# Start-up and slot reordering: PE warm-up matmuls, early Exp table use, ACT-side weight split, deferred weight splits and batch norm, and a new order of scores, k projection and attention pieces

A Trainium2 kernel in raw Bass, reviewed for correctness before it was run.

## The reference

~~~python
import numpy as np
import jax
import jax.numpy as jnp
def _softmax(x, axis=-1):
    return jax.nn.softmax(x, axis=axis)
def _gelu(x):
    return jax.nn.gelu(x, approximate=True)
def _silu(x):
    return jax.nn.silu(x)
def _sigmoid(x):
    return jax.nn.sigmoid(x)
def _layernorm(x, axis=-1, eps=1e-05):
    m = jnp.mean(x, axis=axis, keepdims=True)
    v = jnp.var(x, axis=axis, keepdims=True)
    return (x - m) / jnp.sqrt(v + eps)
def _scatter_add(tgt, idx, src, axis=0):
    return tgt.at[idx].add(src)
def _segment_sum(src, seg, n):
    return jax.ops.segment_sum(src, seg, n)
kernel_name = 'mk_xattn_seq_d2_seqx_r4_2575f5'
def setup_inputs(seed: int=0):
    np.random.seed(seed)
    _w = jnp.asarray
    def _rec_inputs():
        import jax
        import jax.numpy as jnp
        _rk = jax.random.key(seed)
        x = -0.000125 + 0.9999 * jax.random.normal(jax.random.fold_in(_rk, 1), (16, 256, 512), jnp.float32)
        _lenS = 256 - jax.random.randint(jax.random.fold_in(_rk, 7), (16,), 0, max(1, 256 // 4) + 1, jnp.int32)
        _lenS2 = 256 - jax.random.randint(jax.random.fold_in(_rk, 8), (16,), 0, max(1, 256 // 4) + 1, jnp.int32)
        _ctx_2048P = jax.random.normal(jax.random.fold_in(_rk, 11), (16, 16, 512), jnp.float32)
        _ctx_2048c = jax.random.dirichlet(jax.random.fold_in(_rk, 511), 0.3 * jnp.ones((16,), jnp.float32), (16, 256))
        _ctx_2048t = jnp.einsum('bsk,bkd->bsd', _ctx_2048c, _ctx_2048P)
        _ctx_2048t = _ctx_2048t * jax.lax.rsqrt(jnp.mean(jnp.square(_ctx_2048t)) + 1e-12) * 0.953939
        ctx_2048 = -1.52775e-05 + 0.999936 * (_ctx_2048t + 0.3 * jax.random.normal(jax.random.fold_in(_rk, 611), (16, 256, 512), jnp.float32))
        return (x, ctx_2048)
    x, ctx_2048 = _rec_inputs()
    def _L0_xattn_setup():
        import jax, jax.numpy as jnp
        import numpy as np
        B, C, CI, N = (16, 256, 128, 512)
        EPS = 1e-05
        def _conv1x1(w, b, x):
            return jnp.einsum('oc,bcn->bon', w, x) + b[None, :, None]
        key = jax.random.key(seed)
        ks = jax.random.split(key, 14)
        s = 0.02
        return {'x': jax.random.normal(ks[0], (B, C, N), jnp.float32), 'x_2': jax.random.normal(ks[1], (B, C, N), jnp.float32), 'theta_w': jax.random.normal(ks[2], (CI, C), jnp.float32) * s, 'theta_b': jax.random.normal(ks[3], (CI,), jnp.float32) * s, 'phi_w': jax.random.normal(ks[4], (CI, C), jnp.float32) * s, 'phi_b': jax.random.normal(ks[5], (CI,), jnp.float32) * s, 'g_w': jax.random.normal(ks[6], (CI, C), jnp.float32) * s, 'g_b': jax.random.normal(ks[7], (CI,), jnp.float32) * s, 'w_w': jax.random.normal(ks[8], (C, CI), jnp.float32) * s, 'w_b': jax.random.normal(ks[9], (C,), jnp.float32) * s, 'bn_gamma': jax.random.normal(ks[10], (C,), jnp.float32), 'bn_beta': jax.random.normal(ks[11], (C,), jnp.float32), 'bn_mean': jax.random.normal(ks[12], (C,), jnp.float32), 'bn_var': jax.random.uniform(ks[13], (C,), jnp.float32, 0.5, 1.5)}
    _L0_xattn_all = _L0_xattn_setup()
    _L0_xattn_in = {k: v for k, v in _L0_xattn_all.items() if k in ('theta_w', 'theta_b', 'phi_w', 'phi_b', 'g_w', 'g_b', 'w_w', 'w_b', 'bn_gamma', 'bn_beta', 'bn_mean', 'bn_var')}
    del _L0_xattn_all
    def _L1_xattn_setup():
        import jax, jax.numpy as jnp
        import numpy as np
        B, C1, C2, N = (8, 256, 256, 512)
        D = C2 // 8
        key = jax.random.key(seed)
        ks = jax.random.split(key, 8)
        s1 = 1.0 / np.sqrt(C1)
        s2 = 1.0 / np.sqrt(C2)
        return {'x1': jax.random.normal(ks[0], (B, C1, N), jnp.float32), 'x2': jax.random.normal(ks[1], (B, C2, N), jnp.float32), 'Wq': jax.random.uniform(ks[2], (D, C1), jnp.float32, -s1, s1), 'bq': jax.random.uniform(ks[3], (D,), jnp.float32, -s1, s1), 'Wk': jax.random.uniform(ks[4], (D, C2), jnp.float32, -s2, s2), 'bk': jax.random.uniform(ks[5], (D,), jnp.float32, -s2, s2), 'Wv': jax.random.uniform(ks[6], (C1, C2), jnp.float32, -s2, s2), 'bv': jax.random.uniform(ks[7], (C1,), jnp.float32, -s2, s2)}
    _L1_xattn_all = _L1_xattn_setup()
    _L1_xattn_in = {k: v for k, v in _L1_xattn_all.items() if k in ('Wq', 'bq', 'Wk', 'bk', 'Wv', 'bv')}
    del _L1_xattn_all
    return {'x': x, 'ctx_2048': ctx_2048, 'L0_xattn_theta_w': _L0_xattn_in['theta_w'], 'L0_xattn_theta_b': _L0_xattn_in['theta_b'], 'L0_xattn_phi_w': _L0_xattn_in['phi_w'], 'L0_xattn_phi_b': _L0_xattn_in['phi_b'], 'L0_xattn_g_w': _L0_xattn_in['g_w'], 'L0_xattn_g_b': _L0_xattn_in['g_b'], 'L0_xattn_w_w': _L0_xattn_in['w_w'], 'L0_xattn_w_b': _L0_xattn_in['w_b'], 'L0_xattn_bn_gamma': _L0_xattn_in['bn_gamma'], 'L0_xattn_bn_beta': _L0_xattn_in['bn_beta'], 'L0_xattn_bn_mean': _L0_xattn_in['bn_mean'], 'L0_xattn_bn_var': _L0_xattn_in['bn_var'], 'L1_xattn_Wq': _L1_xattn_in['Wq'], 'L1_xattn_bq': _L1_xattn_in['bq'], 'L1_xattn_Wk': _L1_xattn_in['Wk'], 'L1_xattn_bk': _L1_xattn_in['bk'], 'L1_xattn_Wv': _L1_xattn_in['Wv'], 'L1_xattn_bv': _L1_xattn_in['bv']}
def reference(x, ctx_2048, L0_xattn_theta_w, L0_xattn_theta_b, L0_xattn_phi_w, L0_xattn_phi_b, L0_xattn_g_w, L0_xattn_g_b, L0_xattn_w_w, L0_xattn_w_b, L0_xattn_bn_gamma, L0_xattn_bn_beta, L0_xattn_bn_mean, L0_xattn_bn_var, L1_xattn_Wq, L1_xattn_bq, L1_xattn_Wk, L1_xattn_bk, L1_xattn_Wv, L1_xattn_bv):
    import jax
    import jax.numpy as jnp
    def _L0_xattn_ref(x, x_2, theta_w, theta_b, phi_w, phi_b, g_w, g_b, w_w, w_b, bn_gamma, bn_beta, bn_mean, bn_var):
        import jax, jax.numpy as jnp
        import numpy as np
        B, C, CI, N = (16, 256, 128, 512)
        EPS = 1e-05
        def _conv1x1(w, b, x):
            return jnp.einsum('oc,bcn->bon', w, x) + b[None, :, None]
        g_x = _conv1x1(g_w, g_b, x_2).transpose(0, 2, 1)
        theta_x = _conv1x1(theta_w, theta_b, x).transpose(0, 2, 1)
        phi_x = _conv1x1(phi_w, phi_b, x_2)
        W = jnp.einsum('bnc,bcm->bnm', theta_x, phi_x) / phi_x.shape[-1]
        y = jnp.einsum('bnm,bmc->bnc', W, g_x).transpose(0, 2, 1)
        wy = _conv1x1(w_w, w_b, y)
        inv_std = jax.lax.rsqrt(bn_var + EPS)
        wy = bn_gamma[None, :, None] * (wy - bn_mean[None, :, None]) * inv_std[None, :, None] + bn_beta[None, :, None]
        return wy + x
    def _L1_xattn_ref(x1, x2, Wq, bq, Wk, bk, Wv, bv):
        import jax, jax.numpy as jnp
        import numpy as np
        B, C1, C2, N = (8, 256, 256, 512)
        D = C2 // 8
        q = jnp.einsum('bcn,dc->bnd', x1, Wq) + bq
        k = jnp.einsum('bcn,dc->bdn', x2, Wk) + bk[:, None]
        v = jnp.einsum('bcn,dc->bdn', x2, Wv) + bv[:, None]
        attn = jax.nn.softmax(jnp.einsum('bnd,bdm->bnm', q, k), axis=2)
        attn_out = jnp.einsum('bcm,bnm->bcn', v, attn)
        return attn_out + x1
    x = _L0_xattn_ref(x, ctx_2048, L0_xattn_theta_w, L0_xattn_theta_b, L0_xattn_phi_w, L0_xattn_phi_b, L0_xattn_g_w, L0_xattn_g_b, L0_xattn_w_w, L0_xattn_w_b, L0_xattn_bn_gamma, L0_xattn_bn_beta, L0_xattn_bn_mean, L0_xattn_bn_var)
    x = _L1_xattn_ref(x, ctx_2048, L1_xattn_Wq, L1_xattn_bq, L1_xattn_Wk, L1_xattn_bk, L1_xattn_Wv, L1_xattn_bv)
    return x
_drawn_inputs = setup_inputs
def setup_inputs(seed=0):
    import zlib
    import numpy as np
    out = dict(_drawn_inputs(seed))
    spreads = {}
    factors = {'L0_xattn_theta_w': 3.266,
     'L0_xattn_theta_b': 8.0,
     'L0_xattn_phi_w': 3.147,
     'L0_xattn_phi_b': 8.0,
     'L0_xattn_g_w': 3.456,
     'L0_xattn_g_b': 8.0,
     'L0_xattn_w_w': 3.179,
     'L0_xattn_w_b': 4.075,
     'L1_xattn_bk': 64.0,
     'L1_xattn_bv': 2.824,
     'L1_xattn_bq': 7.213}
    for name, (base, spread) in spreads.items():
        noise = np.random.default_rng([zlib.crc32(name.encode()), seed]).standard_normal(out[name].shape)
        drawn = base * np.exp(spread * noise) if base else spread * noise
        out[name] = jnp.asarray(drawn.astype(out[name].dtype))
    for name, factor in factors.items():
        out[name] = (out[name] * factor).astype(out[name].dtype)
    return out
~~~

## The kernel before

This version passed the check below.

~~~python
from collections import namedtuple
from contextlib import ExitStack
import concourse.bass as bass
from concourse import mybir
P = 128
F32 = mybir.dt.float32
F32R = mybir.dt.float32r
ALU = mybir.AluOpType
ACT = mybir.ActivationFunctionType
AX_X = mybir.AxisListType.X
EPS = 1e-5
COL_THETA_B, COL_BQ, COL_BK, COL_BV, COL_WB, COL_GAMMA, COL_BETA, COL_MEAN, COL_VAR = 0, 1, 2, 3, 5, 7, 9, 11, 13
COLS = 15
class Batch(namedtuple("Batch", "pair parity")):
    def number(self):
        return self.pair * 2 + self.parity
    def plus(self, n):
        both = self.parity + n
        return Batch(self.pair + both // 2, both % 2)
def count(batch, per_batch, done):
    return batch.number() * per_batch + done
def xattn_kernel(nc, x, ctx, w_pgv, w_pack_a, w_pack_b, CI, D, out):
    B, C, N = x.shape
    A_COLS, B_COLS = w_pack_a.shape[1], w_pack_b.shape[1]
    CK, NT, REP = C // P, N // P, P // D
    PG = 2 * CI
    assert CI == P and N == 512 and PG + C == 512 and REP == NT and B % 2 == 0
    x_rows = x.rearrange("b (k p) n -> b p k n", p=P)
    ctx_rows = ctx.rearrange("b (k p) n -> b p k n", p=P)
    out_rows = out.rearrange("b (k p) n -> b k p n", p=P)
    with ExitStack() as stack:
        def sb(name, shape, dt=F32):
            return stack.enter_context(nc.sbuf_tensor(name, shape, dt))
        def ps(name):
            return stack.enter_context(nc.psum_tensor(name, [P, 512], F32))
        def sem(name):
            return stack.enter_context(nc.semaphore(name))
        s_ps = [ps(f"s_ps{j}") for j in range(NT)]
        pv_ps = [ps(f"pv_ps{c}") for c in range(CK)]
        ring_ps = [ps(f"ring_ps{r}") for r in range(2)]
        k_ps = pv_ps[0]
        q_ps, q_st_ps = s_ps[2], s_ps[3]
        RING = ["pgv0", "pgv1", "pgv2", "pgv3", "theta", "mt", "t1", "wy0", "wy1"]
        def bank(batch, item):
            return ring_ps[(batch.parity * len(RING) + RING.index(item)) % 2]
        def pt_bank(i, last_batch):
            return [ring_ps[0], ring_ps[1], s_ps[0], s_ps[1]][i] if last_batch else s_ps[i]
        pack_a = sb("pack_a", [P, A_COLS])
        pack_b = sb("pack_b", [P, B_COLS])
        def views(pack, widths):
            ends = [sum(widths[:n + 1]) for n in range(len(widths))]
            return [pack[:, end - width:end] for end, width in zip(ends, widths)]
        wk, bpg, ident, vec = views(pack_a, (CK * P, PG, P, COLS))
        wtheta_raw, ww_raw, wq = views(pack_b, (CK * CI, CK * CI, CK * D))
        wk_raw, wq, wtheta_raw, ww_raw = (w.rearrange("p (k n) -> p k n", k=CK) for w in (wk, wq, wtheta_raw, ww_raw))
        pgv_raw = sb("pgv_raw", [P, CK, 512])
        pgv_wh = sb("pgv_wh", [P, CK, 512], F32R)
        pgv_wl = sb("pgv_wl", [P, CK, 512], F32R)
        wk_h = sb("wk_h", [P, CK, P], F32R)
        wk_l = sb("wk_l", [P, CK, P], F32R)
        wtheta_h = sb("wtheta_h", [P, CK, CI], F32R)
        wtheta_l = sb("wtheta_l", [P, CK, CI], F32R)
        ww_scaled = sb("ww_scaled", [P, CK, CI])
        ww = sb("ww", [P, C])
        stack_sel = {part: sb(f"sel_{part}", [P, NT, REP, D], F32R) for part in "hl"}
        STACK_GROUPS = {"h": (0, 2), "l": (1, 3)}
        K_LOW = slice(2 * D, 4 * D)
        bn = sb("bn", [P, 8, CK])
        bn_shift = sb("bn_shift", [P, CK])
        x_sb = [sb(f"x_sb{p}", [P, CK, N]) for p in range(2)]
        ctx_sb = [sb(f"ctx_sb{p}", [P, CK, N]) for p in range(2)]
        ctx_h = [sb(f"ctx_h{p}", [P, CK, N], F32R) for p in range(2)]
        ctx_l = [sb(f"ctx_l{p}", [P, CK, N], F32R) for p in range(2)]
        x_h = sb("x_h", [P, CK, N], F32R)
        x_l = sb("x_l", [P, CK, N], F32R)
        phig = sb("phig", [P, NT, PG])
        theta_h = sb("theta_h", [P, N], F32R)
        theta_l = sb("theta_l", [P, N], F32R)
        mt = sb("mt", [P, CI])
        t1_h = sb("t1_h", [P, C], F32R)
        t1_l = sb("t1_l", [P, C], F32R)
        x1 = [sb(f"x1_{p}", [P, CK, N]) for p in range(2)]
        v_h = [sb(f"v_h{p}", [P, NT, C], F32R) for p in range(2)]
        v_l = [sb(f"v_l{p}", [P, NT, C], F32R) for p in range(2)]
        q_h, q_l = sb("q_h", [P, P], F32R), sb("q_l", [P, P], F32R)
        k_st = [sb(f"k_st{p}", [P, N], F32R) for p in range(2)]
        q_st = sb("q_st", [P, N], F32R)
        negmax = sb("negmax", [P, NT])
        rowsum = sb("rowsum", [P, NT])
        rowinv = sb("rowinv", [P, NT])
        probs = sb("probs", [P, NT, N])
        pt_h = sb("pt_h", [P, NT, N], F32R)
        pt_l = sb("pt_l", [P, NT, N], F32R)
        out_sb = [sb(f"out_sb{p}", [P, CK, N]) for p in range(2)]
        pack_a_loaded, pack_b_loaded = sem("pack_a_loaded"), sem("pack_b_loaded")
        pgv_loaded = sem("pgv_loaded")
        ctx_loaded = [sem(f"ctx_loaded{p}") for p in range(2)]
        x_loaded = [sem(f"x_loaded{p}") for p in range(2)]
        stored = [sem(f"stored{p}") for p in range(2)]
        bn_steps, std_ready = sem("bn_steps"), sem("std_ready")
        ww_scaled_done, ww_ready, ww_saved = sem("ww_scaled_done"), sem("ww_ready"), sem("ww_saved")
        weights_split, sel_steps = sem("weights_split"), sem("sel_steps")
        SEL_STEPS = len(stack_sel) + REP
        ctx_h_done, ctx_l_done = sem("ctx_h_done"), sem("ctx_l_done")
        x_h_done, x_l_done = sem("x_h_done"), sem("x_l_done")
        k_ready, pgv_ready, theta_ready, mt_ready = sem("k_ready"), sem("pgv_ready"), sem("theta_ready"), sem("mt_ready")
        t1_ready, wy_ready, q_ready = sem("t1_ready"), sem("wy_ready"), sem("q_ready")
        q_st_ready = sem("q_st_ready")
        s_ready, pt_ready, pv_ready = sem("s_ready"), sem("pt_ready"), sem("pv_ready")
        kh_saved, vh_saved, thetah_saved, mt_saved = sem("kh_saved"), sem("vh_saved"), sem("thetah_saved"), sem("mt_saved")
        t1h_saved, qh_saved, exp_done, probs_done_act = sem("t1h_saved"), sem("qh_saved"), sem("exp_done"), sem("probs_done_act")
        q_st_saved = sem("q_st_saved")
        pth_saved = sem("pth_saved")
        pgv_saved, x1_saved, negmax_done, rowinv_done = sem("pgv_saved"), sem("x1_saved"), sem("negmax_done"), sem("rowinv_done")
        ptl_saved, out_saved, probs_done_dve = sem("ptl_saved"), sem("out_saved"), sem("probs_done_dve")
        kl_saved, ql_saved, thetal_saved, t1l_saved = sem("kl_saved"), sem("ql_saved"), sem("thetal_saved"), sem("t1l_saved")
        block = stack.enter_context(nc.Block())
        def run_slots(eng, slot):
            slot(Batch(-1, 1), True, False)
            slot(Batch(0, 0), True, True)
            slot(Batch(0, 1), True, True)
            with eng.Fori(1, B // 2 - 1) as pair:
                slot(Batch(pair, 0), True, True)
                slot(Batch(pair, 1), True, True)
            slot(Batch(B // 2 - 1, 0), True, True)
            slot(Batch(B // 2 - 1, 1), False, True)
        def is_at_least(batch, n):
            return batch.number() >= n if isinstance(batch.pair, int) else True
        def is_at_most(batch, n):
            return batch.number() <= n if isinstance(batch.pair, int) else n >= B - 3
        @block.sync
        def _(sp):
            sp.dma_start(ctx_sb[0][:], ctx_rows[0]).then_inc(ctx_loaded[0], 16)
            sp.dma_start(pgv_raw[:], w_pgv.rearrange("(k p) n -> p k n", p=P)).then_inc(pgv_loaded, 16)
            sp.dma_start(pack_a[:], w_pack_a).then_inc(pack_a_loaded, 16)
            sp.dma_start(x_sb[0][:], x_rows[0]).then_inc(x_loaded[0], 16)
            sp.dma_start(pack_b[:], w_pack_b).then_inc(pack_b_loaded, 16)
            sp.dma_start(ctx_sb[1][:], ctx_rows[1]).then_inc(ctx_loaded[1], 16)
            sp.dma_start(x_sb[1][:], x_rows[1]).then_inc(x_loaded[1], 16)
            def slot(b, layer0, layer1):
                if not layer1:
                    return
                n, p = b.number(), b.parity
                if is_at_most(b, B - 3):
                    sp.wait_ge(ctx_h_done, count(b, 1, 1))
                    sp.wait_ge(ctx_l_done, count(b, 1, 1))
                    sp.dma_start(ctx_sb[p][:], ctx_rows[n + 2]).then_inc(ctx_loaded[p], 16)
                    sp.wait_ge(x1_saved, count(b, CK, CK))
                    sp.dma_start(x_sb[p][:], x_rows[n + 2]).then_inc(x_loaded[p], 16)
                for c in range(CK):
                    sp.wait_ge(out_saved, count(b, CK, c + 1))
                    sp.dma_start(out_rows[n, c], out_sb[p][:, c, :]).then_inc(stored[p], 16)
            run_slots(sp, slot)
            for p in range(2):
                sp.wait_ge(stored[p], 16 * CK * (B // 2))
        @block.gpsimd
        def _(pool):
            def split_low(b):
                pool.wait_ge(ctx_h_done, count(b, 1, 1))
                nc.gpsimd.tensor_tensor(ctx_l[b.parity][:], ctx_sb[b.parity][:], ctx_h[b.parity][:].bitcast(F32),
                                        ALU.subtract).then_inc(ctx_l_done, 1)
            def split_x(a):
                pool.wait_ge(x_h_done, count(a, 1, 1))
                nc.gpsimd.tensor_tensor(x_l[:], x_sb[a.parity][:], x_h[:].bitcast(F32), ALU.subtract).then_inc(x_l_done, 1)
            for sel in stack_sel.values():
                nc.gpsimd.memset(sel[:].bitcast(mybir.dt.uint32), 0).then_inc(sel_steps, 1)
            pool.wait_ge(sel_steps, len(stack_sel))
            pool.wait_ge(pack_a_loaded, 16)
            for key, groups in STACK_GROUPS.items():
                for g in groups:
                    nc.gpsimd.tensor_copy(stack_sel[key][:, :, g, :],
                                          ident.rearrange("p (j d) -> p j d", j=NT)).then_inc(sel_steps, 1)
            split_x(Batch(0, 0))
            def slot(b, layer0, layer1):
                if is_at_most(b, B - 3):
                    split_low(b.plus(2))
                    split_x(b.plus(2))
            run_slots(pool, slot)
        @block.scalar
        def _(act):
            act.wait_ge(ctx_loaded[0], 16)
            nc.scalar.copy(ctx_h[0][:], ctx_sb[0][:]).then_inc(ctx_h_done, 1)
            act.wait_ge(pack_a_loaded, 16)
            act.wait_ge(bn_steps, 1)
            nc.scalar.activation(bn[:, 1, :], bn[:, 0, :], ACT.Sqrt).then_inc(std_ready, 1)
            def save_k_high(a):
                act.wait_ge(k_ready, count(a, 1, 1))
                nc.scalar.activation(k_st[a.parity][:], k_ps[:], ACT.Identity,
                                     bias=vec[:, COL_BK:COL_BK + 1]).then_inc(kh_saved, 1)
            def save_v_high(a, j):
                act.wait_ge(pgv_ready, count(a, NT, j + 1))
                nc.scalar.copy(v_h[a.parity][:, j, :], bank(a, f"pgv{j}")[:, PG:]).then_inc(vh_saved, 1)
            def exponential(b, j):
                act.wait_ge(negmax_done, count(b, NT, j + 1))
                nc.scalar.activation(probs[:, j, :], s_ps[j][:], ACT.Exp, bias=negmax[:, j:j + 1],
                                     accum_out=rowsum[:, j:j + 1]).then_inc(exp_done, 1)
            def normalise(b, j):
                act.wait_ge(rowinv_done, count(b, 2, 2))
                nc.scalar.activation(probs[:, j, :], probs[:, j, :], ACT.Copy,
                                     scale=rowinv[:, j:j + 1]).then_inc(probs_done_act, 1)
            def slot(b, layer0, layer1):
                a = b.plus(1)
                if layer0 and layer1:
                    save_k_high(a)
                if layer1:
                    exponential(b, 0)
                    exponential(b, 1)
                if layer0:
                    save_v_high(a, 0)
                if layer1:
                    exponential(b, 2)
                    exponential(b, 3)
                if layer0:
                    save_v_high(a, 1)
                if layer1 and layer0:
                    normalise(b, 2)
                if layer0:
                    save_v_high(a, 2)
                if layer0:
                    save_v_high(a, 3)
                if layer1 and layer0:
                    normalise(b, 3)
                if layer0:
                    act.wait_ge(theta_ready, count(a, 1, 1))
                    nc.scalar.activation(theta_h[:], bank(a, "theta")[:], ACT.Identity,
                                         bias=vec[:, COL_THETA_B:COL_THETA_B + 1]).then_inc(thetah_saved, 1)
                if layer1:
                    for i in range(NT):
                        act.wait_ge(pt_ready, count(b, NT, i + 1))
                        nc.scalar.copy(pt_h[:, i, :], pt_bank(i, not layer0)[:]).then_inc(pth_saved, 1)
                if layer0:
                    act.wait_ge(mt_ready, count(a, 1, 1))
                    nc.scalar.copy(mt[:], bank(a, "mt")[:, 0:CI]).then_inc(mt_saved, 1)
                    if not layer1:
                        save_k_high(a)
                    act.wait_ge(t1_ready, count(a, 1, 1))
                    nc.scalar.copy(t1_h[:], bank(a, "t1")[:, 0:C]).then_inc(t1h_saved, 1)
                    act.wait_ge(q_ready, count(a, 1, 1))
                    nc.scalar.activation(q_h[:], q_ps[:, 0:P], ACT.Identity,
                                         bias=vec[:, COL_BQ:COL_BQ + 1]).then_inc(qh_saved, 1)
                    act.wait_ge(q_st_ready, count(a, 1, 1))
                    nc.scalar.copy(q_st[:], q_st_ps[:]).then_inc(q_st_saved, 1)
            run_slots(act, slot)
        @block.vector
        def _(dve):
            def split_high(b):
                dve.wait_ge(ctx_loaded[b.parity], (b.pair + 1) * 16)
                nc.vector.tensor_copy(ctx_h[b.parity][:], ctx_sb[b.parity][:]).then_inc(ctx_h_done, 1)
            def split_x_high(a):
                dve.wait_ge(x_loaded[a.parity], (a.pair + 1) * 16)
                if is_at_least(a, 1):
                    dve.wait_ge(theta_ready, count(a.plus(-1), 1, 1))
                nc.vector.tensor_copy(x_h[:], x_sb[a.parity][:]).then_inc(x_h_done, 1)
            steps = [0]
            var, std, inv, sq, half, scale, diff, prod = (bn[:, k, :] for k in range(8))
            def step(instruction):
                steps[0] += 1
                instruction.then_inc(bn_steps, 1)
                dve.wait_ge(bn_steps, steps[0])
            def col(c):
                return vec[:, c:c + CK]
            dve.wait_ge(ctx_h_done, 1)
            nc.vector.tensor_tensor(ctx_l[0][:], ctx_sb[0][:], ctx_h[0][:].bitcast(F32), ALU.subtract).then_inc(ctx_l_done, 1)
            dve.wait_ge(pack_a_loaded, 16)
            step(nc.vector.tensor_scalar(var, col(COL_VAR), EPS, None, ALU.add))
            dve.wait_ge(pgv_loaded, 16)
            nc.vector.tensor_copy(pgv_wh[:], pgv_raw[:]).then_inc(weights_split, 1)
            dve.wait_ge(weights_split, 1)
            nc.vector.tensor_tensor(pgv_wl[:], pgv_raw[:], pgv_wh[:].bitcast(F32), ALU.subtract).then_inc(weights_split, 1)
            split_x_high(Batch(0, 0))
            dve.wait_ge(pack_b_loaded, 16)
            nc.vector.tensor_copy(wtheta_h[:], wtheta_raw).then_inc(weights_split, 1)
            dve.wait_ge(weights_split, 3)
            nc.vector.tensor_tensor(wtheta_l[:], wtheta_raw, wtheta_h[:].bitcast(F32), ALU.subtract).then_inc(weights_split, 1)
            nc.vector.tensor_copy(wk_h[:], wk_raw).then_inc(weights_split, 1)
            dve.wait_ge(weights_split, 5)
            nc.vector.tensor_tensor(wk_l[:], wk_raw, wk_h[:].bitcast(F32), ALU.subtract).then_inc(weights_split, 1)
            def batch_norm():
                dve.wait_ge(std_ready, 1)
                step(nc.vector.reciprocal(inv, std))
                step(nc.vector.tensor_tensor(sq, inv, inv, ALU.mult))
                step(nc.vector.tensor_tensor(half, sq, var, ALU.mult))
                step(nc.vector.tensor_scalar(half, half, -0.5, 1.5, ALU.mult, ALU.add))
                step(nc.vector.tensor_tensor(inv, inv, half, ALU.mult))
                step(nc.vector.tensor_tensor(scale, inv, col(COL_GAMMA), ALU.mult))
                for c in range(CK):
                    nc.vector.tensor_scalar(ww_scaled[:, c, :], ww_raw[:, c, :], scale[:, c:c + 1], 1.0 / N,
                                            ALU.mult, ALU.mult).then_inc(ww_scaled_done, 1)
                step(nc.vector.tensor_tensor(diff, col(COL_WB), col(COL_MEAN), ALU.subtract))
                step(nc.vector.tensor_tensor(prod, diff, scale, ALU.mult))
                step(nc.vector.tensor_tensor(bn_shift[:], prod, col(COL_BETA), ALU.add))
            def save_ww():
                dve.wait_ge(ww_ready, 1)
                nc.vector.tensor_copy(ww[:], s_ps[1][:, 0:C]).then_inc(ww_saved, 1)
            def row_max(b, j):
                dve.wait_ge(s_ready, count(b, NT, j + 1))
                nc.vector.tensor_reduce(negmax[:, j:j + 1], s_ps[j][:], AX_X, ALU.max, negate=True).then_inc(negmax_done, 1)
            def row_inverse(b, h):
                dve.wait_ge(exp_done, count(b, NT, 2 * h + 2))
                nc.vector.reciprocal(rowinv[:, 2 * h:2 * h + 2], rowsum[:, 2 * h:2 * h + 2]).then_inc(rowinv_done, 1)
            def normalise(b, j):
                dve.wait_ge(rowinv_done, count(b, 2, j // 2 + 1))
                nc.vector.tensor_scalar(probs[:, j, :], probs[:, j, :], rowinv[:, j:j + 1], None,
                                        ALU.mult).then_inc(probs_done_dve, 1)
            def save_pgv(a, j):
                src = bank(a, f"pgv{j}")
                dve.wait_ge(vh_saved, count(a, NT, j + 1))
                nc.vector.tensor_tensor(phig[:, j, :], src[:, 0:PG], bpg, ALU.add)
                nc.vector.tensor_tensor(v_l[a.parity][:, j, :], src[:, PG:], v_h[a.parity][:, j, :].bitcast(F32),
                                        ALU.subtract).then_inc(pgv_saved, 1)
            def save_k_low(a):
                dve.wait_ge(kh_saved, count(a, 1, 1))
                low = k_st[a.parity][K_LOW]
                nc.vector.scalar_tensor_tensor(low, k_ps[K_LOW], vec[K_LOW, COL_BK:COL_BK + 1], low.bitcast(F32),
                                               ALU.add, ALU.subtract).then_inc(kl_saved, 1)
            def save_low(high_saved, a, src, bias, high, low, saved):
                dve.wait_ge(high_saved, count(a, 1, 1))
                if bias is None:
                    nc.vector.tensor_tensor(low[:], src, high[:].bitcast(F32), ALU.subtract).then_inc(saved, 1)
                else:
                    nc.vector.scalar_tensor_tensor(low[:], src, vec[:, bias:bias + 1], high[:].bitcast(F32),
                                                   ALU.add, ALU.subtract).then_inc(saved, 1)
            def save_x1(a, c):
                dve.wait_ge(wy_ready, count(a, CK, c + 1))
                if c == 0:
                    dve.wait_ge(x_loaded[a.parity], (a.pair + 1) * 16)
                nc.vector.scalar_tensor_tensor(x1[a.parity][:, c, :], bank(a, f"wy{c}")[:], bn_shift[:, c:c + 1],
                                               x_sb[a.parity][:, c, :], ALU.add, ALU.add).then_inc(x1_saved, 1)
            def save_out(b, c):
                dve.wait_ge(pv_ready, count(b, CK, c + 1))
                if c == 0 and is_at_least(b, 2):
                    dve.wait_ge(stored[b.parity], b.pair * (16 * CK))
                nc.vector.scalar_tensor_tensor(out_sb[b.parity][:, c, :], pv_ps[c][:], vec[:, COL_BV + c:COL_BV + c + 1],
                                               x1[b.parity][:, c, :], ALU.add, ALU.add).then_inc(out_saved, 1)
            def save_pt_low(b, last_batch):
                for i in range(NT):
                    dve.wait_ge(pth_saved, count(b, NT, i + 1))
                    nc.vector.tensor_tensor(pt_l[:, i, :], pt_bank(i, last_batch)[:], pt_h[:, i, :].bitcast(F32),
                                            ALU.subtract).then_inc(ptl_saved, 1)
            def slot(b, layer0, layer1):
                a = b.plus(1)
                if layer1:
                    for j in range(NT):
                        row_max(b, j)
                else:
                    batch_norm()
                if layer0:
                    save_pgv(a, 0)
                else:
                    save_out(b.plus(-1), 1)
                if layer1:
                    row_inverse(b, 0)
                    if not layer0:
                        normalise(b, 0)
                        normalise(b, 1)
                    row_inverse(b, 1)
                    if layer0:
                        normalise(b, 0)
                    else:
                        normalise(b, 2)
                        normalise(b, 3)
                if layer0:
                    save_pgv(a, 1)
                    if layer1:
                        normalise(b, 1)
                    save_pgv(a, 2)
                    save_pgv(a, 3)
                if layer0 and layer1:
                    save_k_low(a)
                if not layer1:
                    save_ww()
                if is_at_most(b, B - 3):
                    split_high(b.plus(2))
                if layer0:
                    save_low(thetah_saved, a, bank(a, "theta")[:], COL_THETA_B, theta_h, theta_l, thetal_saved)
                if not layer1:
                    save_k_low(a)
                if layer1:
                    save_pt_low(b, not layer0)
                if layer0:
                    save_low(t1h_saved, a, bank(a, "t1")[:, 0:C], None, t1_h, t1_l, t1l_saved)
                if is_at_most(b, B - 3):
                    split_x_high(b.plus(2))
                if layer0:
                    for c in range(CK):
                        save_x1(a, c)
                if layer1:
                    save_out(b, 0)
                if layer0:
                    save_low(qh_saved, a, q_ps[:, 0:P], COL_BQ, q_h, q_l, ql_saved)
                if layer1 and not is_at_most(b, B - 3) and layer0:
                    pass
                elif layer1:
                    save_out(b, 1)
            run_slots(dve, slot)
        @block.tensor
        def _(pe):
            def transpose_ww():
                pe.wait_ge(ww_scaled_done, CK)
                for c in range(CK):
                    last = nc.tensor.transpose(s_ps[1][:, c * P:(c + 1) * P], ww_scaled[:, c, :], ident)
                last.then_inc(ww_ready, 1)
            def split_product(dst, pairs, late_moving=True, late=None):
                order = ((0, 0), (1, 0), (0, 1)) if late_moving else ((0, 0), (0, 1), (1, 0))
                for n, (i, j) in enumerate(order):
                    if n == 2 and late:
                        pe.wait_ge(*late)
                    for m, (stationary, moving) in enumerate(pairs):
                        last = nc.tensor.matmul(dst, stationary[i], moving[j], start=(n == 0 and m == 0),
                                                stop=(n == 2 and m == len(pairs) - 1))
                return last
            def project_k(a):
                p = a.parity
                pe.wait_ge(ctx_l_done, count(a, 1, 1))
                if is_at_least(a, 2):
                    pe.wait_ge(out_saved, count(a.plus(-2), CK, 1))
                elif is_at_least(a, 1):
                    pe.wait_ge(kl_saved, count(a.plus(-1), 1, 1))
                if is_at_most(a, 0):
                    pe.wait_ge(weights_split, 6)
                split_product(k_ps[:], [((wk_h[:, kk, :], wk_l[:, kk, :]), (ctx_h[p][:, kk, :], ctx_l[p][:, kk, :]))
                                        for kk in range(CK)]).then_inc(k_ready, 1)
            def project_pgv(a, j):
                p = a.parity
                if j == 0:
                    pe.wait_ge(ctx_l_done, count(a, 1, 1))
                if j >= 2:
                    pe.wait_ge(pgv_saved, count(a, NT, j - 1))
                elif is_at_least(a, 1):
                    pe.wait_ge(x1_saved, count(a.plus(-1), CK, j + 1))
                first = is_at_most(a, 0) and j == 0
                if first:
                    pe.wait_ge(weights_split, 1)
                split_product(bank(a, f"pgv{j}")[:],
                              [((ctx_h[p][:, kk, j * P:(j + 1) * P], ctx_l[p][:, kk, j * P:(j + 1) * P]),
                                (pgv_wh[:, kk, :], pgv_wl[:, kk, :])) for kk in range(CK)],
                              late=(weights_split, 2) if first else None).then_inc(pgv_ready, 1)
            def project_theta(a):
                pe.wait_ge(x_l_done, count(a, 1, 1))
                pe.wait_ge(pgv_saved, count(a, NT, 3))
                if is_at_most(a, 0):
                    pe.wait_ge(weights_split, 4)
                split_product(bank(a, "theta")[:],
                              [((wtheta_h[:, kk, :], wtheta_l[:, kk, :]), (x_h[:, kk, :], x_l[:, kk, :]))
                               for kk in range(CK)]).then_inc(theta_ready, 1)
            def product_mt(a):
                pe.wait_ge(pgv_saved, count(a, NT, NT))
                for j in range(NT):
                    last = nc.tensor.matmul(bank(a, "mt")[:, 0:CI], phig[:, j, CI:PG], phig[:, j, 0:CI],
                                            start=(j == 0), stop=(j == NT - 1))
                last.then_inc(mt_ready, 1)
            def product_t1(a):
                pe.wait_ge(thetal_saved, count(a, 1, 1))
                pe.wait_ge(mt_saved, count(a, 1, 1))
                if is_at_most(a, 0):
                    pe.wait_ge(ww_saved, 1)
                nc.tensor.matmul(bank(a, "t1")[:, 0:C], mt[:], ww[:], start=True, stop=True).then_inc(t1_ready, 1)
            def product_wy(a, c):
                if c == 0:
                    pe.wait_ge(t1h_saved, count(a, 1, 1))
                cols = slice(c * P, (c + 1) * P)
                split_product(bank(a, f"wy{c}")[:],
                              [((t1_h[:, cols], t1_l[:, cols]), (theta_h[:], theta_l[:]))],
                              late_moving=False, late=(t1l_saved, count(a, 1, 1))).then_inc(wy_ready, 1)
            def project_q(a):
                pe.wait_ge(x1_saved, count(a, CK, CK))
                if is_at_most(a, 0):
                    pe.wait_ge(pack_b_loaded, 16)
                if is_at_least(a, 1):
                    pe.wait_ge(ptl_saved, count(a.plus(-1), NT, NT))
                for kk in range(CK):
                    for j in range(NT):
                        last = nc.tensor.matmul(q_ps[j * D:(j + 1) * D, 0:P], wq[:, kk, :],
                                                x1[a.parity][:, kk, j * P:(j + 1) * P],
                                                start=(kk == 0), stop=(kk == CK - 1), tile_position=(0, j * D))
                last.then_inc(q_ready, 1)
            def stack_q(a):
                pe.wait_ge(ql_saved, count(a, 1, 1))
                if is_at_most(a, 0):
                    pe.wait_ge(sel_steps, SEL_STEPS)
                for j in range(NT):
                    for part, src in (("h", q_h), ("l", q_l)):
                        last = nc.tensor.matmul(q_st_ps[:, j * P:(j + 1) * P],
                                                stack_sel[part][:, j].rearrange("p r d -> p (r d)"), src[:],
                                                start=(part == "h"), stop=(part == "l"))
                last.then_inc(q_st_ready, 1)
            def scores(b):
                pe.wait_ge(q_st_saved, count(b, 1, 1))
                pe.wait_ge(kl_saved, count(b, 1, 1))
                for j in range(NT):
                    nc.tensor.matmul(s_ps[j][:], q_st[:, j * P:(j + 1) * P], k_st[b.parity][:], start=True,
                                     stop=True).then_inc(s_ready, 1)
            def transpose_probs(b, last_batch):
                def block(i, j):
                    return nc.tensor.transpose(pt_bank(i, last_batch)[:, j * P:(j + 1) * P], probs[:, j, i * P:(i + 1) * P], ident)
                if last_batch:
                    for j in range(NT):
                        pe.wait_ge(probs_done_dve, count(b, 2, j + 1))
                        for i in range(NT):
                            done = block(i, j)
                            if j == NT - 1:
                                done.then_inc(pt_ready, 1)
                else:
                    pe.wait_ge(probs_done_dve, count(b, 2, 2))
                    pe.wait_ge(probs_done_act, count(b, 2, 2))
                    for i in range(NT):
                        for j in range(NT):
                            done = block(i, j)
                        done.then_inc(pt_ready, 1)
            def attend(b, c, steps):
                p = b.parity
                for step in steps:
                    i, n = divmod(step, 3)
                    if step == 0:
                        if c == 0 and is_at_most(b, B - 2):
                            pe.wait_ge(kl_saved, count(b.plus(1), 1, 1))
                        if is_at_least(b, 1):
                            pe.wait_ge(out_saved, count(b.plus(-1), CK, c + 1))
                    if c == 0 and n == 0:
                        pe.wait_ge(ptl_saved, count(b, NT, i + 1))
                    v, pt = ((v_h, pt_h), (v_h, pt_l), (v_l, pt_h))[n]
                    last = nc.tensor.matmul(pv_ps[c][:], v[p][:, i, c * P:(c + 1) * P], pt[:, i, :],
                                            start=(step == 0), stop=(step == 3 * NT - 1))
                if 3 * NT - 1 in steps:
                    last.then_inc(pv_ready, 1)
            def slot(b, layer0, layer1):
                a = b.plus(1)
                ahead = layer0 and is_at_least(b, 0) and not is_at_least(b, 1)
                if layer0 and layer1 and not ahead:
                    project_k(a)
                if layer1:
                    scores(b)
                if layer0 and not ahead:
                    project_pgv(a, 0)
                if layer0:
                    project_pgv(a, 1)
                    project_pgv(a, 2)
                    project_pgv(a, 3)
                    project_theta(a)
                if layer1:
                    transpose_probs(b, not layer0)
                if not layer1:
                    transpose_ww()
                if layer0:
                    product_mt(a)
                if not layer1:
                    project_k(a)
                if layer1:
                    attend(b, 0, range(0, 3))
                if layer0:
                    product_t1(a)
                if layer1:
                    attend(b, 0, range(3, 3 * NT))
                if layer0:
                    product_wy(a, 0)
                    product_wy(a, 1)
                if layer1:
                    attend(b, 1, range(0, 5))
                else:
                    project_k(a.plus(1))
                if layer0:
                    project_q(a)
                if layer1:
                    attend(b, 1, range(5, 9))
                else:
                    project_pgv(a.plus(1), 0)
                if layer0:
                    stack_q(a)
                if layer1:
                    attend(b, 1, range(9, 3 * NT))
            run_slots(pe, slot)
def pack_vectors(C, CI, D, theta_b, bq, bk, over_c):
    import numpy as np
    cols = [theta_b.reshape(CI, 1), np.concatenate([bq] * (P // D)).reshape(P, 1),
            np.concatenate([bk] * (P // D)).reshape(P, 1)]
    cols += [v.reshape(C // P, P).T for v in over_c]
    return np.ascontiguousarray(np.concatenate(cols, axis=1))
def kernel(**inputs):
    import numpy as np
    import concourse.bacc as bacc
    from concourse.bass_utils import run_bass_kernel_spmd
    a = {k: np.asarray(v) for k, v in inputs.items()}
    B, C, N = a["x"].shape
    CI, D = a["L0_xattn_theta_w"].shape[0], a["L1_xattn_Wq"].shape[0]
    def rows_of(w):
        return w.reshape(C // P, P, -1).transpose(1, 0, 2).reshape(P, -1)
    vectors = pack_vectors(C, CI, D, a["L0_xattn_theta_b"], a["L1_xattn_bq"], a["L1_xattn_bk"],
                           [a["L1_xattn_bv"], a["L0_xattn_w_b"], a["L0_xattn_bn_gamma"],
                            a["L0_xattn_bn_beta"], a["L0_xattn_bn_mean"], a["L0_xattn_bn_var"]])
    b_pg = np.concatenate([a["L0_xattn_phi_b"], a["L0_xattn_g_b"]])
    arrays = {
        "x_dram": a["x"],
        "ctx_dram": a["ctx_2048"],
        "w_pgv_dram": np.concatenate([a["L0_xattn_phi_w"].T, a["L0_xattn_g_w"].T, a["L1_xattn_Wv"].T], axis=1),
        "w_pack_a_dram": np.concatenate([rows_of(np.tile(a["L1_xattn_Wk"].T, (1, P // D))), np.broadcast_to(b_pg, (P, 2 * CI)),
                                         np.eye(P, dtype=np.float32), vectors], axis=1),
        "w_pack_b_dram": np.concatenate([rows_of(a["L0_xattn_theta_w"].T), rows_of(a["L0_xattn_w_w"]),
                                         rows_of(a["L1_xattn_Wq"].T)], axis=1),
    }
    arrays = {k: np.ascontiguousarray(v) for k, v in arrays.items()}
    nc = bacc.Bacc("TRN2", target_bir_lowering=False, num_devices=1)
    args = [nc.dram_tensor(k, v.shape, mybir.dt.from_np(v.dtype), kind="ExternalInput").ap() for k, v in arrays.items()]
    out = nc.dram_tensor("out_dram", (B, C, N), F32, kind="ExternalOutput").ap()
    xattn_kernel(nc, *args, CI, D, out)
    r = run_bass_kernel_spmd(nc, [arrays], core_ids=[0])
    return r.results[0]["out_dram"]
~~~

## The change

The change shortens the prologue and tightens the steady state of the two-layer cross-attention pipeline. The change shortens the prologue and tightens the steady state: TensorE runs 20 throwaway bf16 matmuls while inputs load, ScalarE takes over the high half of the phi/g/v weights, the theta and k weight splits and the Sqrt move into the first slot beside the first projections, and the batch-norm chain moves behind `save_pgv(a, 2)` in that slot. A dummy `Exp` pulls the table switch forward. In later slots `scores(b)` goes ahead of `project_k(a)`, ScalarE and VectorE follow that order, and the attention matmuls are cut at new points to fill the waits around `product_wy`, `project_q` and `stack_q`.

~~~diff
--- before.py
+++ after.py
@@ -8,8 +8,9 @@
 ALU = mybir.AluOpType
 ACT = mybir.ActivationFunctionType
 AX_X = mybir.AxisListType.X
 EPS = 1e-5
+WARM_UP = 20
 COL_THETA_B, COL_BQ, COL_BK, COL_BV, COL_WB, COL_GAMMA, COL_BETA, COL_MEAN, COL_VAR = 0, 1, 2, 3, 5, 7, 9, 11, 13
 COLS = 15
 class Batch(namedtuple("Batch", "pair parity")):
     def number(self):
@@ -66,8 +67,10 @@
         STACK_GROUPS = {"h": (0, 2), "l": (1, 3)}
         K_LOW = slice(2 * D, 4 * D)
         bn = sb("bn", [P, 8, CK])
         bn_shift = sb("bn_shift", [P, CK])
+        warm = sb("warm", [P, N], mybir.dt.bfloat16)
+        exp_warm = sb("exp_warm", [P, CK])
         x_sb = [sb(f"x_sb{p}", [P, CK, N]) for p in range(2)]
         ctx_sb = [sb(f"ctx_sb{p}", [P, CK, N]) for p in range(2)]
         ctx_h = [sb(f"ctx_h{p}", [P, CK, N], F32R) for p in range(2)]
         ctx_l = [sb(f"ctx_l{p}", [P, CK, N], F32R) for p in range(2)]
@@ -98,8 +101,9 @@
         x_loaded = [sem(f"x_loaded{p}") for p in range(2)]
         stored = [sem(f"stored{p}") for p in range(2)]
         bn_steps, std_ready = sem("bn_steps"), sem("std_ready")
         ww_scaled_done, ww_ready, ww_saved = sem("ww_scaled_done"), sem("ww_ready"), sem("ww_saved")
+        warm_filled, pgv_wh_done = sem("warm_filled"), sem("pgv_wh_done")
         weights_split, sel_steps = sem("weights_split"), sem("sel_steps")
         SEL_STEPS = len(stack_sel) + REP
         ctx_h_done, ctx_l_done = sem("ctx_h_done"), sem("ctx_l_done")
         x_h_done, x_l_done = sem("x_h_done"), sem("x_l_done")
@@ -127,8 +131,10 @@
         def is_at_least(batch, n):
             return batch.number() >= n if isinstance(batch.pair, int) else True
         def is_at_most(batch, n):
             return batch.number() <= n if isinstance(batch.pair, int) else n >= B - 3
+        def is_second(batch):
+            return is_at_most(batch, 1) and is_at_least(batch, 1)
         @block.sync
         def _(sp):
             sp.dma_start(ctx_sb[0][:], ctx_rows[0]).then_inc(ctx_loaded[0], 16)
             sp.dma_start(pgv_raw[:], w_pgv.rearrange("(k p) n -> p k n", p=P)).then_inc(pgv_loaded, 16)
@@ -179,11 +185,10 @@
         @block.scalar
         def _(act):
             act.wait_ge(ctx_loaded[0], 16)
             nc.scalar.copy(ctx_h[0][:], ctx_sb[0][:]).then_inc(ctx_h_done, 1)
-            act.wait_ge(pack_a_loaded, 16)
-            act.wait_ge(bn_steps, 1)
-            nc.scalar.activation(bn[:, 1, :], bn[:, 0, :], ACT.Sqrt).then_inc(std_ready, 1)
+            act.wait_ge(pgv_loaded, 16)
+            nc.scalar.copy(pgv_wh[:], pgv_raw[:]).then_inc(pgv_wh_done, 1)
             def save_k_high(a):
                 act.wait_ge(k_ready, count(a, 1, 1))
                 nc.scalar.activation(k_st[a.parity][:], k_ps[:], ACT.Identity,
                                      bias=vec[:, COL_BK:COL_BK + 1]).then_inc(kh_saved, 1)
@@ -199,15 +204,23 @@
                 nc.scalar.activation(probs[:, j, :], probs[:, j, :], ACT.Copy,
                                      scale=rowinv[:, j:j + 1]).then_inc(probs_done_act, 1)
             def slot(b, layer0, layer1):
                 a = b.plus(1)
-                if layer0 and layer1:
+                if not layer1:
+                    save_v_high(a, 0)
+                    act.wait_ge(bn_steps, 1)
+                    nc.scalar.activation(bn[:, 1, :], bn[:, 0, :], ACT.Sqrt).then_inc(std_ready, 1)
+                elif is_second(a):
                     save_k_high(a)
-                if layer1:
+                    save_v_high(a, 0)
                     exponential(b, 0)
                     exponential(b, 1)
-                if layer0:
-                    save_v_high(a, 0)
+                else:
+                    exponential(b, 0)
+                    exponential(b, 1)
+                    if layer0:
+                        save_k_high(a)
+                        save_v_high(a, 0)
                 if layer1:
                     exponential(b, 2)
                     exponential(b, 3)
                 if layer0:
@@ -231,8 +244,9 @@
                 if layer0:
                     act.wait_ge(mt_ready, count(a, 1, 1))
                     nc.scalar.copy(mt[:], bank(a, "mt")[:, 0:CI]).then_inc(mt_saved, 1)
                     if not layer1:
+                        nc.scalar.activation(exp_warm[:], bn[:, 1, :], ACT.Exp)
                         save_k_high(a)
                     act.wait_ge(t1_ready, count(a, 1, 1))
                     nc.scalar.copy(t1_h[:], bank(a, "t1")[:, 0:C]).then_inc(t1h_saved, 1)
                     act.wait_ge(q_ready, count(a, 1, 1))
@@ -258,24 +272,21 @@
                 instruction.then_inc(bn_steps, 1)
                 dve.wait_ge(bn_steps, steps[0])
             def col(c):
                 return vec[:, c:c + CK]
+            nc.vector.memset(warm[:], 0.0).then_inc(warm_filled, 1)
             dve.wait_ge(ctx_h_done, 1)
             nc.vector.tensor_tensor(ctx_l[0][:], ctx_sb[0][:], ctx_h[0][:].bitcast(F32), ALU.subtract).then_inc(ctx_l_done, 1)
+            dve.wait_ge(pgv_wh_done, 1)
+            nc.vector.tensor_tensor(pgv_wl[:], pgv_raw[:], pgv_wh[:].bitcast(F32), ALU.subtract).then_inc(weights_split, 1)
             dve.wait_ge(pack_a_loaded, 16)
             step(nc.vector.tensor_scalar(var, col(COL_VAR), EPS, None, ALU.add))
-            dve.wait_ge(pgv_loaded, 16)
-            nc.vector.tensor_copy(pgv_wh[:], pgv_raw[:]).then_inc(weights_split, 1)
-            dve.wait_ge(weights_split, 1)
-            nc.vector.tensor_tensor(pgv_wl[:], pgv_raw[:], pgv_wh[:].bitcast(F32), ALU.subtract).then_inc(weights_split, 1)
             split_x_high(Batch(0, 0))
-            dve.wait_ge(pack_b_loaded, 16)
-            nc.vector.tensor_copy(wtheta_h[:], wtheta_raw).then_inc(weights_split, 1)
-            dve.wait_ge(weights_split, 3)
-            nc.vector.tensor_tensor(wtheta_l[:], wtheta_raw, wtheta_h[:].bitcast(F32), ALU.subtract).then_inc(weights_split, 1)
-            nc.vector.tensor_copy(wk_h[:], wk_raw).then_inc(weights_split, 1)
-            dve.wait_ge(weights_split, 5)
-            nc.vector.tensor_tensor(wk_l[:], wk_raw, wk_h[:].bitcast(F32), ALU.subtract).then_inc(weights_split, 1)
+            def split_weights(raw, high, low, done):
+                dve.wait_ge(pack_b_loaded, 16)
+                nc.vector.tensor_copy(high[:], raw).then_inc(weights_split, 1)
+                dve.wait_ge(weights_split, done + 1)
+                nc.vector.tensor_tensor(low[:], raw, high[:].bitcast(F32), ALU.subtract).then_inc(weights_split, 1)
             def batch_norm():
                 dve.wait_ge(std_ready, 1)
                 step(nc.vector.reciprocal(inv, std))
                 step(nc.vector.tensor_tensor(sq, inv, inv, ALU.mult))
@@ -338,17 +349,20 @@
                     nc.vector.tensor_tensor(pt_l[:, i, :], pt_bank(i, last_batch)[:], pt_h[:, i, :].bitcast(F32),
                                             ALU.subtract).then_inc(ptl_saved, 1)
             def slot(b, layer0, layer1):
                 a = b.plus(1)
+                if not layer1:
+                    save_pgv(a, 0)
+                    split_weights(wtheta_raw, wtheta_h, wtheta_l, 1)
+                elif is_second(a):
+                    save_pgv(a, 0)
                 if layer1:
                     for j in range(NT):
                         row_max(b, j)
-                else:
-                    batch_norm()
-                if layer0:
+                if not layer0:
+                    save_out(b.plus(-1), 1)
+                elif layer1 and not is_second(a):
                     save_pgv(a, 0)
-                else:
-                    save_out(b.plus(-1), 1)
                 if layer1:
                     row_inverse(b, 0)
                     if not layer0:
                         normalise(b, 0)
@@ -362,9 +376,13 @@
                 if layer0:
                     save_pgv(a, 1)
                     if layer1:
                         normalise(b, 1)
+                    else:
+                        split_weights(wk_raw, wk_h, wk_l, 3)
                     save_pgv(a, 2)
+                    if not layer1:
+                        batch_norm()
                     save_pgv(a, 3)
                 if layer0 and layer1:
                     save_k_low(a)
                 if not layer1:
@@ -394,8 +412,11 @@
                     save_out(b, 1)
             run_slots(dve, slot)
         @block.tensor
         def _(pe):
+            pe.wait_ge(warm_filled, 1)
+            for _ in range(WARM_UP):
+                nc.tensor.matmul(s_ps[3][:], warm[:, 0:P], warm[:], start=True, stop=True)
             def transpose_ww():
                 pe.wait_ge(ww_scaled_done, CK)
                 for c in range(CK):
                     last = nc.tensor.transpose(s_ps[1][:, c * P:(c + 1) * P], ww_scaled[:, c, :], ident)
@@ -416,9 +437,9 @@
                     pe.wait_ge(out_saved, count(a.plus(-2), CK, 1))
                 elif is_at_least(a, 1):
                     pe.wait_ge(kl_saved, count(a.plus(-1), 1, 1))
                 if is_at_most(a, 0):
-                    pe.wait_ge(weights_split, 6)
+                    pe.wait_ge(weights_split, 5)
                 split_product(k_ps[:], [((wk_h[:, kk, :], wk_l[:, kk, :]), (ctx_h[p][:, kk, :], ctx_l[p][:, kk, :]))
                                         for kk in range(CK)]).then_inc(k_ready, 1)
             def project_pgv(a, j):
                 p = a.parity
@@ -429,18 +450,18 @@
                 elif is_at_least(a, 1):
                     pe.wait_ge(x1_saved, count(a.plus(-1), CK, j + 1))
                 first = is_at_most(a, 0) and j == 0
                 if first:
-                    pe.wait_ge(weights_split, 1)
+                    pe.wait_ge(pgv_wh_done, 1)
                 split_product(bank(a, f"pgv{j}")[:],
                               [((ctx_h[p][:, kk, j * P:(j + 1) * P], ctx_l[p][:, kk, j * P:(j + 1) * P]),
                                 (pgv_wh[:, kk, :], pgv_wl[:, kk, :])) for kk in range(CK)],
-                              late=(weights_split, 2) if first else None).then_inc(pgv_ready, 1)
+                              late=(weights_split, 1) if first else None).then_inc(pgv_ready, 1)
             def project_theta(a):
                 pe.wait_ge(x_l_done, count(a, 1, 1))
                 pe.wait_ge(pgv_saved, count(a, NT, 3))
                 if is_at_most(a, 0):
-                    pe.wait_ge(weights_split, 4)
+                    pe.wait_ge(weights_split, 3)
                 split_product(bank(a, "theta")[:],
                               [((wtheta_h[:, kk, :], wtheta_l[:, kk, :]), (x_h[:, kk, :], x_l[:, kk, :]))
                                for kk in range(CK)]).then_inc(theta_ready, 1)
             def product_mt(a):
@@ -524,14 +545,13 @@
                 if 3 * NT - 1 in steps:
                     last.then_inc(pv_ready, 1)
             def slot(b, layer0, layer1):
                 a = b.plus(1)
-                ahead = layer0 and is_at_least(b, 0) and not is_at_least(b, 1)
-                if layer0 and layer1 and not ahead:
+                if layer1:
+                    scores(b)
+                if layer0 and layer1 and not is_second(a):
                     project_k(a)
-                if layer1:
-                    scores(b)
-                if layer0 and not ahead:
+                if layer0 and not is_second(a):
                     project_pgv(a, 0)
                 if layer0:
                     project_pgv(a, 1)
                     project_pgv(a, 2)
@@ -549,26 +569,27 @@
                     attend(b, 0, range(0, 3))
                 if layer0:
                     product_t1(a)
                 if layer1:
-                    attend(b, 0, range(3, 3 * NT))
+                    attend(b, 0, range(3, 9))
                 if layer0:
                     product_wy(a, 0)
                     product_wy(a, 1)
                 if layer1:
-                    attend(b, 1, range(0, 5))
+                    attend(b, 0, range(9, 3 * NT))
+                    attend(b, 1, range(0, 2))
                 else:
                     project_k(a.plus(1))
                 if layer0:
                     project_q(a)
                 if layer1:
-                    attend(b, 1, range(5, 9))
+                    attend(b, 1, range(2, 7))
                 else:
                     project_pgv(a.plus(1), 0)
                 if layer0:
                     stack_q(a)
                 if layer1:
-                    attend(b, 1, range(9, 3 * NT))
+                    attend(b, 1, range(7, 3 * NT))
             run_slots(pe, slot)
 def pack_vectors(C, CI, D, theta_b, bq, bk, over_c):
     import numpy as np
     cols = [theta_b.reshape(CI, 1), np.concatenate([bq] * (P // D)).reshape(P, 1),
~~~

## The check

The check is the build for the chip, then a run in the instruction-level simulator with its race detector on. The run must end, and the outputs must be finite and agree with the reference within bounds. The ways it can end:

A. it passes
B. a data race: two accesses to the same memory (SBUF, PSUM or DRAM) that nothing orders, a PSUM bank conflict among them
C. a semaphore race: a wait that different increments can meet, or an increment or clear that is not ordered with a wait and can change what the wait sees
D. deadlock or hang: instructions wait on each other for ever, whether the build finds the cycle, the simulator stops, or the run times out
E. NaN or inf turns up in an output or on the way
F. wrong values: finite, but they differ from the reference by more than the check allows
G. a read of memory that was never written or still holds another tile's data, or an access out of bounds
H. the build refuses the kernel: no space, an operand or instruction that the hardware rules do not allow, or a check of the builder such as low-precision accumulation
I. the chip stops the program with an error

## The review, before the run

**Dropped `pack_a_loaded` wait on ScalarE.** This is the riskiest removal, because the `vec[...]` biases live in `pack_a`. ScalarE now waits `act.wait_ge(bn_steps, 1)` in its first slot. VectorE makes that increment only after its own `dve.wait_ge(pack_a_loaded, 16)`. The first bias read (theta) comes later, so it is ordered transitively. Later `bn_steps` increments all follow `std_ready`, so only the first can meet this wait.

**`exp_warm` reads `bn[:, 1, :]`, written by ScalarE itself with no self-wait.** This place deserves the least trust.
- `std_ready` goes to VectorE's `batch_norm()`, which stands before `save_pgv(a, 3)`.
- That call brings `pgv_saved` to 4, on which `product_mt` waits. `mt_ready` is then awaited by ScalarE just before the dummy `Exp`.
- The Sqrt has therefore completed. Nobody writes `bn[:, 1]` again, and `exp_warm` has no reader.

**`weights_split` renumbering.** VectorE is the only producer.
- The counts are `pgv_wl` 1, `wtheta_h` 2, `wtheta_l` 3, `wk_h` 4, `wk_l` 5.
- Self-waits are `done + 1` = 2 and 4. PE waits are late 1, theta 3 and k 5. All match.
- `wk_raw` is in `pack_a`, while `split_weights` waits only on `pack_b`. VectorE waited on `pack_a` earlier in its stream.
- `pgv_wl` reads `pgv_raw` behind `pgv_wh_done`, which follows ScalarE's `pgv_loaded` wait.
- In `project_pgv(0, 0)` the third term is `ctx_h * pgv_wl`, and the late wait stands exactly before it.

**Warm-up.** `warm` is fully memset and guarded by `warm_filled`. The 20 matmuls write `s_ps[3]`, one 512-column fp32 bank. Its next writer is `stack_q(0)` on the same in-order PE, with start set. No other engine touches the bank before that.

**First slot, deadlock hunt.**
- PE runs pgv0..3, theta, `transpose_ww`, mt, k(0), t1, wy, k(1), q(0), pgv(1,0), `stack_q`.
- VectorE runs save_pgv 0, theta split, save_pgv 1, k split, save_pgv 2, batch norm, save_pgv 3, `save_ww`, `split_high(1)`, theta low, k low, t1 low.
- ScalarE runs v0, Sqrt, v1..3, theta, mt, `Exp`, k, t1.
- `std_ready` needs only pgv0 and the `var` step. `ww_ready` needs theta, hence `pgv_saved` 3 and `weights_split` 3, all earlier on VectorE. k(1) needs `ctx_l_done` 2, fed by `split_high(1)`. No cycle.

**Slot 0 (`is_second`).** k(1) and pgv(1,0) were issued in the first slot, so ScalarE's `save_k_high(1)` (`k_ready` 2) and `save_v_high(1, 0)` (`pgv_ready` 5) can precede the exponentials. `save_pgv(1, 0)` overwrites `phig[:, 0]` before `row_max`. Its `vh_saved` 5 wait comes from a PE matmul issued after `product_mt(0)`, so that read is over. Symbolic batches give `is_second` False, since `1 >= B - 3` is False.

**Steady state.** `scores(b)` before `project_k(a)` is safe for the `s_ps` banks: `project_q(b)` waited on all four `ptl_saved` of b-1, the `ql_saved` wait in `stack_q(b)` frees bank 2 (`q_ps`), and `q_st_saved` frees bank 3. `project_k(a)` into `pv_ps[0]` still waits on `out_saved` for (b-1, 0). `attend(b, 0)` still waits on `kl_saved` of b+1. ScalarE runs exp 0 and 1, k, v0, exp 2 and 3; VectorE finishes all `row_max` before `save_pgv(a, 0)`, so neither blocks the other. `k_st` and `v_h` of a's parity were last read in slot b-1, before the PE work that releases their rewrite.

**Attention cuts.** c=0 runs 0–3, 3–9, 9–12. c=1 runs 0–2, 2–7, 7–12. Every step occurs once, and step 11 raises `pv_ready` for each c. All `ptl_saved` waits sit in c=0, still ahead of c=1. `save_out(b, 0)` follows `save_x1` on VectorE and, of PE's work, waits only for c=0 pieces that PE issues before `project_q`.

**Last slot.** `save_out(14, 1)` still follows `row_max(15)`, and the PT banks are unchanged.

**Space and numerics.** SBUF is about 145 KB per partition. The high/low split stays exact to the same order whichever engine rounds the high half; ScalarE already did this for `ctx_h[0]`.

Chances: A 0.91, B 0.03, C 0.01, D 0.02, E 0.005, F 0.01, G 0.005, H 0.01, I 0.00.

Forecast: A

## The result

The version passed the check.

## Which parts matter

Each of these was run through the same check:

- the change without its part at lines 366 to 433 (from `save_pgv(a, 2)`) of the kernel before: deadlocked ("DeadlockException: Deadlock detected! / simulate(): machine quiescent with 48 timeline(s) still parked — deadlock: /   core 0 I-169: parked on SemWait { wait: SyncWait { sync_type: semaphore, id: 118, ant_name: Some("ctx_h_done"), wait_mode: sem_ge_imm, wait_value: Some(2), wait_reg: None }, receive_overhead_ns: 35 }")

## Why

**The shown run.** The change without its part at lines 366 to 433 deadlocked. That stretch contains the in-slot `batch_norm()` call after `save_pgv(a, 2)`, the warm-up loop, and two PE wait values (6 to 5, and `weights_split` to `pgv_wh_done`). The old `batch_norm()` call was removed by a part that stayed in. Whether the `split_weights(wk_raw, ...)` insertion was also left out is not clear from the label, and it does not matter for the explanation.

The message names one parked wait, `ctx_h_done` ≥ 2.
- **Waiter.** The code that first needs 2 is GpSimd in the opening slot: `split_low(b.plus(2))` with b = Batch(-1, 1) gives Batch(0, 1), whose count is 2.
- **Producer.** The second increment comes from VectorE's `split_high(b.plus(2))`, which stands after `save_ww()` in the same slot. `save_ww()` waits for `ww_ready`.
- **Holder.** PE raises `ww_ready` in `transpose_ww()`, after `pe.wait_ge(ww_scaled_done, CK)`. Only `batch_norm()` increments `ww_scaled_done`. With no call left, PE and VectorE stop there, and GpSimd is a downstream victim.

The old `weights_split` 6 would also never be met, since only 5 increments remain in the full change. It is not what the message shows. With `batch_norm()` present, `save_ww()` would finish and `split_high` would run, so `ctx_h_done` would reach 2 even though PE would stop in `project_k(0)`. This is read from the code; that variant was not run.

**Why the full change holds here.** `batch_norm()` stands before `save_pgv(a, 3)` and `save_ww()`. It needs `std_ready`, which ScalarE raises after `save_v_high(a, 0)` and `act.wait_ge(bn_steps, 1)`. These two wait for the first PE projection and for the `var` step of VectorE's prologue. Nothing it waits for stands behind it. Placing it after `save_ww()` would close a cycle, VectorE waiting for `ww_ready` and PE for `ww_scaled_done` (not run).

**Weight counts.** VectorE increments `weights_split` five times: `pgv_wl`, then high and low of theta, then high and low of k. PE waits for 1, 3 and 5, and the self-waits are 2 and 4. The late wait left at its old 2, or the k wait left at its old 6, would never be met.

**`exp_warm` after the Sqrt.** ScalarE does not wait on its own Sqrt. The order goes through `std_ready`, `batch_norm()`, `save_pgv(a, 3)`, `product_mt` and `act.wait_ge(mt_ready, ...)`. Moving the dummy `Exp` ahead of that wait would lose this chain (not run).

**`is_second`.** k(1) and pgv(1, 0) are issued by PE in the opening slot. In Batch(0, 0) ScalarE reads both before that slot's exponentials. VectorE runs `save_pgv(a, 0)` before its row maxima, but `save_k_low(a)` after `save_pgv(a, 3)`. PE skips them there by the same test, so the counts agree: `k_ready` 2 and `pgv_ready` 5.

**Scores before `project_k`.** `scores(b)` writes `s_ps`. All `ptl_saved` of b-1 were awaited in `project_q(b)`, the `ql_saved` wait in `stack_q(b)` frees bank 2 (`q_ps`), and `q_st_saved` frees bank 3. `project_k(a)` still waits for `out_saved` before it writes `pv_ps[0]`.

**Warm-up bank.** `s_ps[3]` has no reader until `stack_q(0)` rewrites it on the same engine.

The pass covers all of these together. The one partial run tests only the stretch it removed, so it does not show which other parts could stand alone. No timing is shown.

## On a chip

The check says nothing about whether the warm-up gains time: the Trainium skill's "TensorE: Matmul & The Clock Gate" says the activity window is free-running, so the benefit of 20 matmuls can vary from run to run. Moving the rounding of `pgv_wh` from VectorE to ScalarE rests, by the code, on `pgv_wl` being computed as `pgv_raw` minus whatever ScalarE wrote. Nothing shown confirms either on a chip.

## The review in hindsight

The forecast was right. The deciding step was the first-slot walk: the review wrote out the order of PE, VectorE and ScalarE and placed batch norm ahead of `save_ww` and `split_high(1)`, noting "k(1) needs `ctx_l_done` 2, fed by `split_high(1)`". That is the neighbourhood where the partial run stopped: `ctx_h_done` never reached 2 because `split_high` stands behind `save_ww`.

The `weights_split` recount, five increments against waits 1, 3 and 5, closed another way to hang.

One small gap: the walk says `std_ready` needs only pgv0 and the `var` step, but does not spell out that `ww_ready` also depends on `ww_scaled_done` from `batch_norm()`. That is the link whose loss the partial run exposes. The conclusion is unaffected, since its VectorE order already has batch norm before `save_ww`.

## What to carry to other kernels

When work moves from a prologue into a slot, check that the new call stands before every wait on the same engine that depends, through other engines, on its output. The partial run deadlocked with the old batch-norm call gone and the new one missing. Recount each semaphore whose increments moved or dropped, and change all of its waits together. In a deadlock report, trace the parked wait back to its producer's place in code order: the named semaphore, here `ctx_h_done`, may be far from the missing increment.
